# A change to a kernel

A Trainium2 kernel in raw Bass. Each change is traced through the code before it is run; then its result is given, and at the end why.

## The inputs

The reference program's inputs, by name, type and shape:

~~~text
x: float32 [2, 128, 256]
ctx_2048: float32 [2, 2048, 256]
L0_xattn_Wq: float32 [256, 256]
L0_xattn_bq: float32 [256]
L0_xattn_Wkv: float32 [256, 512]
L0_xattn_bkv: float32 [512]
L0_xattn_Wp: float32 [256, 256]
L0_xattn_bp: float32 [256]
L0_attn_qkv_w: float32 [768, 256]
L0_attn_q_norm_w: float32 [256]
L0_attn_k_norm_w: float32 [256]
L0_attn_qk_scale: float32 [256, 2]
L0_attn_qk_offset: float32 [256, 2]
L0_attn_lr_w: float32 [12, 256]
L0_attn_lr_b: float32 [12]
L0_attn_w0: float32 [4, 64, 64]
L0_attn_w1: float32 [4, 64, 64]
L0_attn_w2: float32 [4, 64, 64]
L0_attn_ttt_norm_w: float32 [64]
L0_attn_o_proj_w: float32 [256, 256]
L0_ffn_gate_w: float32 [704, 256]
L0_ffn_up_w: float32 [704, 256]
L0_ffn_down_w: float32 [256, 704]
L0_ffn_gate_s: float32 [704]
L0_ffn_up_s: float32 [704]
L0_ffn_down_s: float32 [256]
~~~

## The kernel

This version passes the check below. Parts that the changes do not touch are left out, as marked.

~~~python
from contextlib import ExitStack
import numpy as np
import concourse.bass as bass
from concourse import mybir
F32 = mybir.dt.float32
BF16 = mybir.dt.bfloat16
FP16 = mybir.dt.float16
I8 = mybir.dt.int8
ALU = mybir.AluOpType
ACT = mybir.ActivationFunctionType
AX = mybir.AxisListType
P = 128
B, S, C = 2, 128, 256
H, HD = 16, 16
KEYS = 2 * 2048
CHUNK = 64
TILES = 2
C2 = C // P
PARTS = 3
ROWS = 2 * PARTS * HD
PAIRS = H // 2
BLKS = KEYS // P
GRP = 4
NGRP = BLKS // GRP
KC = 1024
NKC = KEYS // KC
CB = KC // P
PER = 2 * TILES * NKC
NFW, FD = 4, 64
INTER = 704
IB = 6
LAG_V = 9
SLOTS = [k % 3 for k in range(PER - 1)] + [1]
USED = [next(d for d in range(1, PER) if SLOTS[(k - d) % PER] == SLOTS[k]) for k in range(PER)]
OFF = 1024.0
NEG = -1.0e30
LR_BIAS = float(np.log(np.expm1(0.001)))
ROW_SIZES = [("bkv", 2 * C), ("bq", C), ("bp", C)]
LATE_SIZES = [("qn_w", C), ("kn_w", C), ("qk_scale", 2 * C),
             ("qk_off", 2 * C), ("lr_b", 3 * NFW), ("ttt_w", C), ("down_s", C)]
ROW_AT = {}
# ... lines 42 to 45 left out
NROW = _at
# ... lines 47 to 50 left out
NLATE = _at
TAIL_SEMS = ("oT_ps oT x2_ps var2 rstd2 xn2 xT_ps xT qkv_ps vB_ps ss msq rqk vsb qk rope thf thv sqf ss64 r64 fqk fv "
# ... lines 53 to 55 left out
def perceiver_layer(nc, x, ctxT, Wq, Wkv, Wp, rows, ident, identh, qmask, Wqkv, Wo, W02, W1, W1T, Wgate, Wup,
                    Wdown, late_rows, cols, rope, causal, out):
    with ExitStack() as ctx:
        def sb(name, shape, dt=F32):
            return ctx.enter_context(nc.sbuf_tensor(name, shape, dt))
        def psum(name, shape, dt=F32):
            return ctx.enter_context(nc.psum_tensor(name, shape, dt))
        def sem(name):
            return ctx.enter_context(nc.semaphore(name))
        khatT = sb("khatT", [P, PAIRS, KEYS], BF16)
        work = sb("work", [P, 2, KEYS])
        half = GRP * C
        ctx_in = [work[:, 0, s * 1024:(s + 1) * 1024].rearrange("p (c t) -> p c t", c=C2) for s in range(2)]
        kf = [work[:, 0, 2048 + s * half:2048 + (s + 1) * half] for s in range(2)]
        khat = [work[:, 1, s * half:(s + 1) * half] for s in range(2)]
        krem = [work[:, 1, 2048 + s * half:2048 + (s + 1) * half] for s in range(2)]
        vf = sb("vf", [P, BLKS, C])
        vint = sb("vint", [P, BLKS, C], FP16)
        moff = sb("moff", [P, P], FP16)
        front = sb("front", [P, 2048])
        wkv = front[:, 0:C2 * 2 * C].rearrange("p (c n) -> p c n", c=C2)
        wq = front[:, 1024:1024 + C2 * C].rearrange("p (c n) -> p c n", c=C2)
        kint = front[:, 1536:2048].bitcast(I8).rearrange("p (s k) -> p s k", s=2)
        vsum = front[:].bitcast(FP16).rearrange("p (m c) -> p m c", c=C)
        packed = sb("packed", [P, 2, GRP, H, PARTS, HD], BF16)
        levT = sb("levT", [P, 4, CB, P], FP16)
        v8 = packed[:].rearrange("p s b h a d -> p (s b h a d)").bitcast(I8)[:, 0:BLKS * C].rearrange("p (b c) -> p b c", c=C)
        lev = packed[:].rearrange("p s b h a d -> p (s b h a d)").bitcast(FP16)[:, 0:4 * KC].rearrange("p (s k) -> p s k", s=4)
        wp = sb("wp", [P, C2, C])
        vec = sb("vec", [P, NROW])
        idf = sb("idf", [P, P])
        idb = sb("idb", [P, P], BF16)
        qm = sb("qm", [P, 2])
        xs = sb("xs", [P, TILES, C])
        xn = sb("xn", [P, TILES, C])
        xnT = sb("xnT", [P, C2, TILES * P])
        qf = sb("qf", [P, TILES, C])
        qi = sb("qi", [P, TILES * C], I8)
        qpk = sb("qpk", [P, TILES, H, PARTS, HD], BF16)
        qz = sb("qz", [P, PAIRS, 2, TILES * P], BF16)
        qfT = qf[:].rearrange("p t c -> p (t c)").rearrange("p (c t) -> p c t", c=C2)
        st = sb("st", [P, TILES, 6])
        mv = sb("mv", [P, TILES, 2])
        rstd = sb("rstd", [P, TILES])
        expo = sb("expo", [P, 16])
        kam = sb("kam", [P, 3, GRP * H])
        qam = sb("qam", [P, 3, TILES * H])
        vam = levT[:].rearrange("p s m q -> p (s m q)").bitcast(F32).rearrange("p (g c) -> p g c", g=NGRP)
        vmax = sb("vmax", [P, C])
        vcol = sb("vcol", [P, 2, C2])
        vbc = sb("vbc", [P, 2, C])
        smax = sb("smax", [P, 4, NKC])
        nbias = sb("nbias", [P, 4, NKC])
        ntop = sb("ntop", [P, 4])
        fac = sb("fac", [P, 4, NKC])
        fac255 = sb("fac255", [P, 4, NKC])
        esum = sb("esum", [P, 4, NKC])
        psums = sb("psums", [P, 4, NKC])
        den = sb("den", [P, 4, 2])
        oall = sb("oall", [P, TILES, C])
        lw = vf[:].rearrange("p b c -> p (b c)")
        keysm = khatT[:].rearrange("p j k -> p (j k)").bitcast(F32)
        exps = work[:].rearrange("p s k -> p (s k)")
        spare = vint[:].rearrange("p b c -> p (b c)").bitcast(F32)
        taken = {}
        def take(region, n):
            a = taken.get(id(region), 0)
            taken[id(region)] = a + n
            assert a + n <= region.shape[1], (a + n, region.shape)
            return region[:, a:a + n]
        NQ = 3 * C + 3 * NFW
# ... lines 127 to 158 left out
        PT = take(exps, 2 * H * P)
        kM = take(spare, 2 * 8 * B * S)
        hdn, bq_ = PT[:, 0:IB * 256], PT[:, 2048:2048 + IB * 256]
        small = sb("small", [P, 256])
        psS = psum("psS", [P, 3, KC])
        psT = psS[:, 2, :].rearrange("p (s k) -> p s k", s=2)
        psO = psum("psO", [P, 2, 512])
        kvps = [psS[:, s // 2, 512 * (s % 2):512 * (s % 2) + 512] for s in range(4)]
        x_in, w_in, id_in = sem("x_in"), sem("w_in"), sem("id_in")
        wkv_in, vec_in = sem("wkv_in"), sem("vec_in")
        ctx_sem = [sem("ctx_in0"), sem("ctx_in1")]
        kv_ps, kv_evac = sem("kv_ps"), sem("kv_evac")
        khat_ok, hi_ok, rem_ok, mid_ok, split_ok = (sem(n) for n in ("khat_ok", "hi_ok", "rem_ok", "mid_ok", "split_ok"))
        kT_ps, kT_evac = sem("kT_ps"), sem("kT_evac")
        dve_seq, pool_seq, act_seq = sem("dve_seq"), sem("pool_seq"), sem("act_seq")
        expo_ok, var_ok, rstd_ok, xn_ok = sem("expo_ok"), sem("var_ok"), sem("rstd_ok"), sem("xn_ok")
        xnT_ps, xnT_ok, q_ps, qpk_ok, qT_ps, qz_ok = (sem(n) for n in ("xnT_ps", "xnT_ok", "q_ps", "qpk_ok", "qT_ps", "qz_ok"))
        vmax_ok, vmaxT_ps, vcol_ok, vbc_ps, v8_ok, vint_ok = (sem(n) for n in ("vmax_ok", "vmaxT_ps", "vcol_ok", "vbc_ps", "v8_ok", "vint_ok"))
        s_ps, smax_ok, nbias_ok, exp_ok = sem("s_ps"), sem("smax_ok"), sem("nbias_ok"), sem("exp_ok")
        den_seq = sem("den_seq")
        ntop_ok, fac_ok, fac255_ok, lev_ok = sem("ntop_ok"), sem("fac_ok"), sem("fac255_ok"), sem("lev_ok")
        levT_in = [sem("levT_in%d" % n) for n in range(4)]
        pv_ps, o_ok, vsum_ok, moff_ok, sp_step = (sem(n) for n in ("pv_ps", "o_ok", "vsum_ok", "moff_ok", "sp_step"))
        oall_ok = sem("oall_ok")
        out_done = sem("out_done")
        act_step, pool_step = sem("act_step"), sem("pool_step")
        def row(name):
            a, b = ROW_AT[name]
            return vec[:, a:b]
        def over(ap, n):
            return ap.unsqueeze(2).to_broadcast([ap.shape[0], ap.shape[1], n])
        class Chain:
            def __init__(self, eng, s):
                self.eng, self.s, self.n, self.base = eng, s, 0, 0
            def __call__(self, ins):
                self.n += 1
                ins.then_inc(self.s, 1)
                self.eng.wait_ge(self.s, self.base + self.n)
            def loop(self, i, first, steps):
                self.start, self.steps, self.count = self.n, steps, None
                self.base = (i - first) * steps
            def leave(self, iterations):
                assert self.n - self.start == self.steps, (self.n - self.start)
                self.base, self.n = 0, self.start + self.steps * iterations
        def lrow(name):
            a, b = ROW_AT[name]
            return lvec[:, a:b]
        banks = [psS[:, s // 2, 512 * (s % 2):512 * (s % 2) + 512] for s in range(4)] + \
                [psT[:, 0, :], psT[:, 1, :], psO[:, 0, :], psO[:, 1, :]]
        late_w, late_v = sem("late_w"), sem("late_v")
        L = {n: sem("t_" + n) for n in TAIL_SEMS}
        block = ctx.enter_context(nc.Block())
        @block.sync
        def _(sp):
            sp.dma_start(wkv, Wkv.rearrange("(c p) n -> p c n", p=P)).then_inc(wkv_in, 16)
            def load(i, s):
                g = 2 * i + s
                sp.dma_start(ctx_in[s], ctxT.rearrange("(c p) (g t) -> g p c t", p=P, g=NGRP)[g]).then_inc(ctx_sem[s], 16)
# ... lines 217 to 237 left out
            def turn_levels(j, k):
                n = j * PER + k
                sp.wait_ge(lev_ok, n + 1)
                sp.sem_inc(sp_step, 1)
                if not (isinstance(j, int) and j == 0 and k < 4):
                    sp.wait_ge(pv_ps, n - 3)
                    sp.sem_inc(sp_step, 1)
                sp.dma_start_transpose(levT[:, k % 4, :, :], lev[:, k % 4, :]).then_inc(levT_in[k % 4], 16)
            for k in range(PER):
                turn_levels(0, k)
            with sp.Fori(1, PAIRS) as j:
                for k in range(PER):
                    turn_levels(j, k)
            sp.wait_ge(s_ps, 2 * PER)
            sp.dma_start(lvec, late_rows.to_broadcast([P, NLATE])).then_inc(late_v, 16)
            sp.dma_start(colv, cols).then_inc(late_v, 16)
# ... lines 254 to 261 left out
        def _(pe):
            def project(i, s):
                g = i * 2 + s
                pe.wait_ge(ctx_sem[s], (i + 1) * 16)
                for b in range(GRP):
                    if not (isinstance(i, int) and i == 0 and s == 0):
                        pe.wait_ge(kv_evac, (g - 1) * GRP + (b + 1))
                    for c in range(C2):
                        last = nc.tensor.matmul(kvps[b], ctx_in[s][:, c, b * P:(b + 1) * P], wkv[:, c, :],
                                                start=(c == 0), stop=(c == C2 - 1))
                    last.then_inc(kv_ps, 1)
            def turn_keys(g, s):
                pe.wait_ge(split_ok, g + 1)
                for b in range(GRP):
                    pe.wait_ge(kT_evac, g * GRP + b + 1)
                    bank = psT[0:ROWS, b % 2, :].bitcast(BF16)
                    for j in range(PAIRS):
                        last = nc.tensor.transpose(
                            bank[:, j * P:(j + 1) * P],
                            packed[:, s, b, 2 * j:2 * j + 2, :, :].rearrange("p h a d -> p (h a d)"), idb[:])
                    last.then_inc(kT_ps, 1)
# ... lines 283 to 323 left out
            def scores(j, k):
                n = j * PER + k
                sub, t, c = k // (TILES * NKC), k // NKC % TILES, k % NKC
                if not (isinstance(j, int) and j == 0 and k < 3):
                    pe.wait_ge(exp_ok, n - USED[k] + 1)
                for m in range(2):
                    last = nc.tensor.matmul(psS[:, SLOTS[k], m * 512:(m + 1) * 512],
                                            qz[0:ROWS, j, sub, t * P:(t + 1) * P],
                                            khatT[0:ROWS, j, c * KC + m * 512:c * KC + (m + 1) * 512],
                                            start=True, stop=True)
                last.then_inc(s_ps, 1)
            def values(j, k):
                sub, tile, c = k // (TILES * NKC), k // NKC, k % NKC
                pe.wait_ge(levT_in[k % 4], (j * (PER // 4) + k // 4 + 1) * 16)
                if c == 0 and not (isinstance(j, int) and j == 0 and tile < 2):
                    pe.wait_ge(o_ok, j * (2 * TILES) + tile - 1)
                if isinstance(j, int) and j == 0 and k == 0:
                    pe.wait_ge(vint_ok, NGRP)
# ... lines 342 to 351 left out
                last.then_inc(pv_ps, 1)
            def pair(j, first):
                for k in range(PER):
                    scores(j, k)
                    if k >= LAG_V:
                        values(j, k - LAG_V)
                    elif not first:
                        values(j - 1, k - LAG_V + PER)
# ... lines 360 to 364 left out
            def turn4(dst, src, done):
                for t in range(TILES):
                    for c in range(C2):
                        last = nc.tensor.transpose(dst[:, c * 256 + t * P:c * 256 + (t + 1) * P], src(t, c), idf[:])
                last.then_inc(done, 1)
            def dense(dst, srcT, w, done):
                for t in range(TILES):
                    for c in range(C2):
                        last = nc.tensor.matmul(dst[:, t * C:(t + 1) * C], srcT[:, c, t * P:(t + 1) * P], w[:, c, :],
                                                start=(c == 0), stop=(c == C2 - 1))
                last.then_inc(done, 1)
# ... lines 376 to 433 left out
            def self_scores(t):
                keys = (t + 1) * CHUNK
                for q4 in range(4):
                    for b in range(B):
                        dst = (banks[q4] if t == 1 else banks[q4 // 2][:, (q4 % 2) * 256:(q4 % 2) * 256 + 256])
                        last = nc.tensor.matmul(dst[b * CHUNK:(b + 1) * CHUNK, :],
                                                qaT[:, q4 // 2, t * P + b * CHUNK:t * P + (b + 1) * CHUNK],
                                                kMv[:, q4 // 2, (q4 % 2) * 4:(q4 % 2) * 4 + 4, b, 0:keys],
                                                start=True, stop=True)
                last.then_inc(L["score_ps"], 1)
# ... lines 444 to 527 left out
        def _(dve):
# ... lines 529 to 535 left out
            link(last)
            nc.vector.tensor_scalar(rstd[:], mv[:, :, 1], 1e-5, None, ALU.add).then_inc(var_ok, 1)
            dve.wait_ge(rstd_ok, 1)
            for t in range(TILES):
# ... lines 540 to 543 left out
            def keys(i, s):
                g = i * 2 + s
                for b in range(GRP):
                    dve.wait_ge(kv_ps, g * GRP + b + 1)
                    if b == 0 and not (isinstance(i, int) and i == 0):
                        dve.wait_ge(rem_ok, g - 1)
                    nc.vector.tensor_tensor(kf[s][:, b * C:(b + 1) * C], kvps[b][:, 0:C], row("bkv")[:, 0:C], ALU.add)
                    nc.vector.tensor_tensor(vf[:, bass.ds(g * GRP + b, 1), :], kvps[b][:, C:2 * C].unsqueeze(1),
                                            row("bkv")[:, C:2 * C].unsqueeze(1), ALU.add).then_inc(kv_evac, 1)
                dve.wait_ge(kv_evac, (g + 1) * GRP)
                link(nc.vector.tensor_reduce(kam[:, 0, :], kf[s].rearrange("p (m d) -> p m d", d=HD), AX.X, ALU.max,
                                             apply_absolute_value=True))
                link(nc.vector.tensor_scalar(kam[:, 1, :], kam[:, 0, :], 1.0 / 127.0, 1e-8, ALU.mult, ALU.max))
                link(nc.vector.reciprocal(kam[:, 2, :], kam[:, 1, :]))
                link(nc.vector.tensor_tensor(kint[:, s, :].rearrange("p (m d) -> p m d", d=HD),
                                             kf[s].rearrange("p (m d) -> p m d", d=HD), over(kam[:, 2, :], HD), ALU.mult))
                nc.vector.tensor_tensor(khat[s].rearrange("p (m d) -> p m d", d=HD),
                                        kint[:, s, :].rearrange("p (m d) -> p m d", d=HD),
                                        over(kam[:, 1, :], HD), ALU.mult).then_inc(khat_ok, 1)
                link(nc.vector.tensor_reduce(vam[:, bass.ds(g, 1), :].rearrange("p o f -> p (o f)"), vf[:, bass.ds(g * GRP, GRP), :].rearrange("p b f -> p f b"),
                                             AX.X, ALU.max, apply_absolute_value=True))
            keys(0, 0)
            keys(0, 1)
            dve.wait_ge(q_ps, 1)
            link(nc.vector.tensor_tensor(qf[:], psO[:, 1, :].rearrange("p (t c) -> p t c", t=TILES),
                                         row("bq").unsqueeze(1).to_broadcast([P, TILES, C]), ALU.add))
            qv = qf[:].rearrange("p t (h d) -> p (t h) d", d=HD)
            link(nc.vector.tensor_scalar(qf[:], qf[:], HD ** -0.5, None, ALU.mult))
            link(nc.vector.tensor_reduce(qam[:, 0, :], qv, AX.X, ALU.max, apply_absolute_value=True))
            link(nc.vector.tensor_scalar(qam[:, 1, :], qam[:, 0, :], 1.0 / 127.0, 1e-8, ALU.mult, ALU.max))
            link(nc.vector.reciprocal(qam[:, 2, :], qam[:, 1, :]))
            link(nc.vector.tensor_tensor(qi[:].rearrange("p (m d) -> p m d", d=HD), qv, over(qam[:, 2, :], HD), ALU.mult))
            for a in range(PARTS):
                last = nc.vector.tensor_copy(qpk[:, :, :, a, :].rearrange("p t h d -> p (t h) d"),
                                             qi[:].rearrange("p (m d) -> p m d", d=HD))
            last.then_inc(qpk_ok, 1)
            nc.vector.tensor_tensor(xs[:], xs[:], row("bp").unsqueeze(1).to_broadcast([P, TILES, C]), ALU.add)
            with dve.Fori(1, NGRP // 2) as i:
                link.loop(i, 1, 2 * 5)
                keys(i, 0)
                keys(i, 1)
            link.leave(NGRP // 2 - 1)
            nc.vector.tensor_reduce(vmax[:], vam[:].rearrange("p g f -> p f g"), AX.X, ALU.max).then_inc(vmax_ok, 1)
            dve.wait_ge(vmaxT_ps, 1)
            link(nc.vector.tensor_reduce(vcol[:, 0, :], psO[:, 0, 0:C].rearrange("p (c t) -> p c t", c=C2), AX.X, ALU.max))
            link(nc.vector.tensor_scalar(vcol[:, 0, :], vcol[:, 0, :], 1.0 / 127.0, 1e-8, ALU.mult, ALU.max))
            nc.vector.reciprocal(vcol[:, 1, :], vcol[:, 0, :]).then_inc(vcol_ok, 1)
            dve.wait_ge(vbc_ps, 1)
            link(nc.vector.tensor_copy(vbc[:], psO[:, 1, :].rearrange("p (k c) -> p k c", k=2)))
            def score_max(j, k):
                n = j * PER + k
                sub, t, c = k // (TILES * NKC), k // NKC % TILES, k % NKC
                dve.wait_ge(s_ps, n + 1)
                nc.vector.tensor_reduce(smax[:, k // NKC, c:c + 1], psS[:, SLOTS[k], :], AX.X, ALU.max).then_inc(smax_ok, 1)
                dve.wait_ge(smax_ok, n + 1)
                h = j * 2 + sub
                nc.vector.tensor_scalar(nbias[:, k // NKC, c:c + 1], smax[:, k // NKC, c:c + 1],
                                        qam[:, 1, bass.ds(h + t * H, 1)], -1.0, ALU.mult, ALU.mult).then_inc(nbias_ok, 1)
                if c == NKC - 1:
                    dve.wait_ge(nbias_ok, n + 1)
                    nc.vector.tensor_reduce(ntop[:, k // NKC:k // NKC + 1], nbias[:, k // NKC, :], AX.X,
                                            ALU.min).then_inc(ntop_ok, 1)
            def factors(j, tile):
                T = j * (2 * TILES) + tile
                dve.wait_ge(fac_ok, T + 1)
                nc.vector.tensor_scalar(fac255[:, tile, :], fac[:, tile, :], 255.0, None, ALU.mult).then_inc(fac255_ok, 1)
                dve.wait_ge(fac255_ok, T + 1)
                nc.vector.tensor_tensor(psums[:, tile, :], fac255[:, tile, :], esum[:, tile, :], ALU.mult).then_inc(den_seq, 1)
                dve.wait_ge(den_seq, T * 3 + 1)
                nc.vector.tensor_reduce(den[:, tile, 0:1], psums[:, tile, :], AX.X, ALU.add).then_inc(den_seq, 1)
                dve.wait_ge(den_seq, T * 3 + 2)
                nc.vector.reciprocal(den[:, tile, 1:2], den[:, tile, 0:1]).then_inc(den_seq, 1)
            def normalise(j, tile):
                T = j * (2 * TILES) + tile
                sub, t = tile // TILES, tile % TILES
                dve.wait_ge(pv_ps, (T + 1) * NKC)
                dve.wait_ge(den_seq, T * 3 + 3)
                nc.vector.tensor_scalar(oall[:, t, bass.ds(j * 2 * HD + sub * HD, HD)], psO[:, tile % 2, 0:HD],
                                        den[:, tile, 1:2], None, ALU.mult).then_inc(o_ok, 1)
            LAG_N = LAG_V + NKC
            def pair(j, first):
                for k in range(PER):
                    score_max(j, k)
                    if first and k < NGRP:
                        nc.vector.tensor_tensor(v8[:, k * GRP:(k + 1) * GRP, :], vf[:, k * GRP:(k + 1) * GRP, :],
                                                vbc[:, 1:2, :].to_broadcast([P, GRP, C]), ALU.mult).then_inc(v8_ok, 1)
                    if k % NKC == 0:
                        if k >= NKC:
                            factors(j, k // NKC - 1)
                        elif not first:
                            factors(j - 1, 2 * TILES - 1)
                    if k % NKC == LAG_N % NKC:
                        if k >= LAG_N:
                            normalise(j, (k - LAG_N) // NKC)
                        elif not first:
                            normalise(j - 1, (k - LAG_N + PER) // NKC)
            dve.wait_ge(kT_ps, BLKS)
            pair(0, True)
            with dve.Fori(1, PAIRS) as j:
                pair(j, False)
            factors(PAIRS - 1, 2 * TILES - 1)
            for k in range(PER, PER + LAG_V + 1):
                if k % NKC == LAG_N % NKC:
                    normalise(PAIRS - 1, (k - LAG_N) // NKC)
            dve.wait_ge(o_ok, H * TILES)
            nc.vector.tensor_tensor(oall[:], oall[:], vbc[:, 0:1, :].to_broadcast([P, TILES, C]), ALU.mult).then_inc(oall_ok, 1)
            TT, TS, STT = nc.vector.tensor_tensor, nc.vector.tensor_scalar, nc.vector.scalar_tensor_tensor
            def norm(n):
                for t in range(TILES):
                    last = nc.vector.bn_stats(st[:, t, :], xs[:, t, :])
                link(last)
                for t in range(TILES):
                    last = nc.vector.bn_aggr(mv[:, t, :], st[:, t, :])
                link(last)
                TS(rstd[:], mv[:, :, 1], 1e-5, None, ALU.add).then_inc(L["var%d" % n], 1)
                dve.wait_ge(L["rstd%d" % n], 1)
                for t in range(TILES):
                    last = TS(xn[:, t, :], xs[:, t, :], mv[:, t, 0:1], rstd[:, t:t + 1], ALU.subtract, ALU.mult)
                last.then_inc(L["xn%d" % n], 1)
# ... lines 663 to 669 left out
            link(TS(msq, msq, 1.0 / C, 1e-6, ALU.mult, ALU.add))
            dve.sem_inc(L["msq"], 1)
            dve.wait_ge(L["rqk"], 1)
            for t in range(TILES):
# ... lines 674 to 681 left out
            link(TT(ft, ft, per_tile(lrow("qk_off")), ALU.add))
            dve.sem_inc(L["thf"], 1)
            dve.wait_ge(L["thv"], 1)
            link(STT(fv, thv, 1.0, vT0, ALU.add, ALU.mult))
            TS(fv, fv, 0.5, None, ALU.mult).then_inc(L["fv"], 1)
            z, az, sp_ = small[:, 56:68], small[:, 68:80], small[:, 80:92]
            link(TT(z, banks[4][:, C:NQ - 2 * C], lrow("lr_b"), ALU.add))
            link(TS(z, z, LR_BIAS, None, ALU.add))
            link(TS(az, z, -1.0, None, ALU.mult))
            link(TT(az, az, z, ALU.max))
            dve.sem_inc(L["ls1"], 1)
            dve.wait_ge(L["thf"], 2)
            link(STT(f, th, 1.0, f, ALU.add, ALU.mult))
            dve.sem_inc(L["sqf"], 1)
            dve.wait_ge(L["sqf"], 2)
            link(nc.vector.tensor_reduce(r64, th.rearrange("p (m d) -> p m d", d=FD), AX.X, ALU.add))
            link(TS(r64, r64, 4e-12, None, ALU.add))
            dve.sem_inc(L["ss64"], 1)
            dve.wait_ge(L["r64"], 1)
            fm = f.rearrange("p (m d) -> p m d", d=FD)
# ... lines 702 to 704 left out
            for m in range(0, 8, 2):
                for half in range(2):
                    last = TS(kMv[:, half, m].rearrange("p b t c -> p t b c"),
                              banks[1][:, half * 256:(half + 1) * 256].rearrange("p (t b c) -> p t b c", t=TILES, b=B),
                              colv[:, 2 * IB + m:2 * IB + m + 1], None, ALU.mult)
                last.then_inc(L["kM"], 1)
            dve.wait_ge(L["fT_ps"], 1)
            link(nc.vector.tensor_copy(fT[:, 0:4, :].rearrange("p w t -> p (w t)"), banks[2]))
            nc.vector.tensor_copy(fT[:, 4:8, :].rearrange("p w t -> p (w t)"), banks[3]).then_inc(L["fT"], 1)
            dve.wait_ge(L["ls3"], 1)
            link(TS(z, z, 0.0, None, ALU.max))
            link(TT(z, z, sp_, ALU.add))
            lr = z.rearrange("p (k h) -> p k h", k=3)
# ... lines 718 to 736 left out
            def shift(t):
                keys = (t + 1) * CHUNK
                e = (exs[:, 1024:3072] if t == 1 else exs[:, 0:1024]).rearrange("p (h s) -> p h s", h=H)
                ps = psS[:].rearrange("p a k -> p (a k)")[:, 0:H * keys].rearrange("p (h s) -> p h s", h=H)
                mask = caus[:, P - keys:P].unsqueeze(1).to_broadcast([P, H, keys])
                mx = small[:, 96 + t * H:96 + (t + 1) * H]
                link(STT(e, ps, HD ** -0.5, mask, ALU.mult, ALU.add))
                dve.sem_inc(L["shifted"], 1)
                link(nc.vector.tensor_reduce(mx, e, AX.X, ALU.max))
                TT(e, e, over(mx, keys), ALU.subtract).then_inc(L["ls4"], 1)
# ... lines 747 to 763 left out
            for n, t in enumerate((1, 0)):
                dve.wait_ge(L["exps"], n + 1)
                e = (exs[:, 1024:3072] if t == 1 else exs[:, 0:1024]).rearrange("p (h s) -> p h s", h=H)
                link(nc.vector.tensor_reduce(sums[:, t * H:(t + 1) * H], e, AX.X, ALU.add))
            link(nc.vector.reciprocal(sums, sums))
            orr = small[:, 128:136]
            dve.wait_ge(L["osq"], 1)
            link(nc.vector.tensor_reduce(orr, osq.rearrange("p (m d) -> p m d", d=FD), AX.X, ALU.add))
            link(TS(orr, orr, 1.0 / FD, 1e-6, ALU.mult, ALU.add))
            dve.sem_inc(L["oss"], 1)
            dve.wait_ge(L["orr"], 1)
            om = ott.rearrange("p (m d) -> p m d", d=FD)
# ... lines 776 to 801 left out
        def _(act):
            def hi_mid(g, s):
                act.wait_ge(khat_ok, g + 1)
                if not (isinstance(g, int) and g < 2):
                    act.wait_ge(kT_ps, (g - 1) * GRP)
                part = lambda a: packed[:, s, :, :, a, :].rearrange("p b h d -> p (b h) d")
                nc.scalar.activation(part(0), khat[s].rearrange("p (m d) -> p m d", d=HD), ACT.Copy).then_inc(hi_ok, 1)
                act.wait_ge(rem_ok, g + 1)
                nc.scalar.activation(part(1), krem[s].rearrange("p (m d) -> p m d", d=HD), ACT.Copy).then_inc(mid_ok, 1)
            def keep_keys(g):
                for b in range(GRP):
                    act.wait_ge(kT_ps, g * GRP + b + 1)
                    act.sem_inc(act_step, 1)
                    nc.scalar.activation(khatT[0:ROWS, :, bass.ds(g * (GRP * P) + b * P, P)],
                                         psT[0:ROWS, b % 2, :].bitcast(BF16).rearrange("p (j t) -> p j t", j=PAIRS),
                                         ACT.Copy).then_inc(kT_evac, 1)
            hi_mid(0, 0)
# ... lines 819 to 822 left out
            for t in range(TILES):
                for sub in range(2):
                    last = nc.scalar.activation(qz[0:ROWS, :, sub, t * P:(t + 1) * P],
                                                psT[0:ROWS, t, :].bitcast(BF16).rearrange("p (j q) -> p j q", j=PAIRS),
                                                ACT.Copy, scale=qm[0:ROWS, sub:sub + 1])
                last.then_inc(kT_evac, 1)
            with act.Fori(1, NGRP // 2) as i:
                for s in range(2):
                    keep_keys(i * 2 + s - 2)
                    hi_mid(i * 2 + s, s)
            for g in range(NGRP - 2, NGRP):
                keep_keys(g)
            def exponentials(j, k):
                n = j * PER + k
                sub, t, c = k // (TILES * NKC), k // NKC % TILES, k % NKC
                tile = k // NKC
                act.wait_ge(nbias_ok, n + 1)
                if not (isinstance(j, int) and j == 0 and k < 2 * NKC):
                    act.wait_ge(lev_ok, n - 2 * NKC + 1)
                act.sem_inc(act_step, 1)
                nc.scalar.activation(work[:, tile % 2, c * KC:(c + 1) * KC], psS[:, SLOTS[k], :], ACT.Exp,
                                     bias=nbias[:, tile, c:c + 1],
                                     scale=qam[:, 1, bass.ds(j * 2 + sub + t * H, 1)],
                                     accum_out=esum[:, tile, c:c + 1]).then_inc(exp_ok, 1)
                if c == NKC - 1:
                    act.wait_ge(ntop_ok, j * (2 * TILES) + tile + 1)
                    nc.scalar.activation(fac[:, tile, :], nbias[:, tile, :], ACT.Exp, bias=ntop[:, tile:tile + 1],
                                         scale=-1.0).then_inc(fac_ok, 1)
            def pair(j, first):
                for k in range(PER):
                    exponentials(j, k)
                    if first and k < NGRP:
                        act.wait_ge(v8_ok, k + 1)
                        nc.scalar.activation(vint[:, k * GRP:(k + 1) * GRP, :], v8[:, k * GRP:(k + 1) * GRP, :],
                                             ACT.Copy).then_inc(vint_ok, 1)
            pair(0, True)
            with act.Fori(1, PAIRS) as j:
                pair(j, False)
            A = nc.scalar.activation
            chain = Chain(act, act_seq)
            flat = lambda ap: ap.rearrange("p c t -> p (c t)")
            act.wait_ge(L["oT_ps"], 1)
            A(flat(qfT), banks[0], ACT.Copy).then_inc(L["oT"], 1)
            act.wait_ge(L["xT_ps"], 1)
            A(flat(xnT[:]), banks[0], ACT.Copy).then_inc(L["xT"], 1)
            act.wait_ge(L["qkv_ps"], 1)
            for t in range(TILES):
                for w in range(2):
                    A(th[:, (t * 2 + w) * 256:(t * 2 + w + 1) * 256], banks[2 + t][:, w * 256:(w + 1) * 256], ACT.Square,
                      accum_out=small[:, t * 2 + w:t * 2 + w + 1]).then_inc(L["ss"], 1)
            act.wait_ge(L["qkv_ps"], 2)
            A(vT0, banks[4][:, 0:C], ACT.Copy).then_inc(L["vsb"], 1)
            A(thv, banks[4][:, 0:C], ACT.Tanh, scale=0.5).then_inc(L["thv"], 1)
            act.wait_ge(L["vB_ps"], 1)
            A(vB.rearrange("p b c -> p (b c)"), banks[6], ACT.Copy).then_inc(L["vBs"], 1)
            act.wait_ge(L["ss"], 4)
            act.wait_ge(L["thf"], 1)
            A(th, f, ACT.Tanh, scale=0.5).then_inc(L["thf"], 1)
            act.wait_ge(L["sqf"], 1)
            A(th, f, ACT.Square).then_inc(L["sqf"], 1)
            act.wait_ge(L["ls1"], 1)
            chain(A(small[:, 68:80], small[:, 68:80], ACT.Exp, scale=-1.0))
            A(small[:, 80:92], small[:, 68:80], ACT.Ln, bias=1.0).then_inc(L["ls3"], 1)
            act.wait_ge(L["qkT_ps"], 1)
            A(qaT.rearrange("p f t -> p (f t)"), banks[0], ACT.Copy).then_inc(L["qaT"], 1)
            kMv = kM.rearrange("p (f m b t c) -> p f m b t c", f=2, m=8, b=B, t=TILES)
            act.wait_ge(L["kM"], 4)
            for m in range(1, 8, 2):
                for half in range(2):
                    last = A(kMv[:, half, m].rearrange("p b t c -> p t b c"),
                             banks[1][:, half * 256:(half + 1) * 256].rearrange("p (t b c) -> p t b c", t=TILES, b=B),
                             ACT.Copy, scale=colv[:, 2 * IB + m:2 * IB + m + 1])
                last.then_inc(L["kM"], 1)
            byp = lambda ap: ap.rearrange("p (j a e) -> p a j e", j=2, a=2)
            act.wait_ge(L["g_ps"], 1)
            A(byp(t1), psT[:, :, 0:256].rearrange("p a (j k) -> p a j k", j=2)[:, :, :, 0:FD], ACT.Tanh,
              scale=0.5).then_inc(L["tg"], 1)
            A(byp(dsb), psT[:, :, 256:384].rearrange("p a (j e) -> p a j e", j=2), ACT.Copy).then_inc(L["dsb"], 1)
            for t in range(TILES):
                act.wait_ge(*((L["g_ps"], 2) if t == 0 else (L["q1_ps"], 1)))
                if t == 1:
                    act.wait_ge(L["ls4"], 1)
                    A(exs[:, 1024:3072], exs[:, 1024:3072], ACT.Exp).then_inc(L["exps"], 1)
                A(byp(thq[:, t * C:(t + 1) * C]),
                  psO[:, :, t * 256:(t + 1) * 256].rearrange("p a (j k) -> p a j k", j=2)[:, :, :, 0:FD], ACT.Tanh,
                  scale=0.5).then_inc(L["tq"], 1)
            act.wait_ge(L["ls4"], 2)
            A(exs[:, 0:1024], exs[:, 0:1024], ACT.Exp).then_inc(L["exps"], 1)
            act.wait_ge(L["hqT_ps"], 1)
            A(hqT.rearrange("p t j k -> p (t j k)"), banks[2], ACT.Copy).then_inc(L["hqT"], 1)
# ... lines 913 to 926 left out
            hs = small[:, 136:142]
            chain(A(hs, colv[:, 0:IB], ACT.Copy, scale=0.5))
            act.wait_ge(L["bq"], 1)
            act.wait_ge(L["x3T_ps"], 1)
            A(flat(xnT[:]), banks[0], ACT.Copy).then_inc(L["x3T"], 1)
            for k in range(IB):
                act.wait_ge(L["gu_ps"], k + 1)
                A(bq_[:, k * 256:(k + 1) * 256], banks[1 + k][:, 256:512], ACT.Copy, scale=small[:, 142 + k:143 + k])
                A(hdn[:, k * 256:(k + 1) * 256], banks[1 + k][:, 0:256], ACT.Tanh, scale=hs[:, k:k + 1]).then_inc(L["thg"], 1)
        @block.gpsimd
        def _(pool):
            nc.gpsimd.memset(expo[:], -0.5).then_inc(expo_ok, 1)
            pool.wait_ge(expo_ok, 1)
            pool.wait_ge(var_ok, 1)
            nc.gpsimd.tensor_tensor(rstd[:], rstd[:], expo[:, 0:TILES], ALU.pow).then_inc(rstd_ok, 1)
            def remainders(g, s):
                v = lambda ap: ap.rearrange("p (m d) -> p m d", d=HD)
                part = lambda a: packed[:, s, :, :, a, :].rearrange("p b h d -> p (b h) d")
                pool.wait_ge(hi_ok, g + 1)
                if not (isinstance(g, int) and g < 2):
                    pool.wait_ge(split_ok, g - 1)
                nc.gpsimd.tensor_tensor(v(krem[s]), v(khat[s]), part(0), ALU.subtract).then_inc(rem_ok, 1)
                pool.wait_ge(mid_ok, g + 1)
                nc.gpsimd.tensor_tensor(part(2), v(krem[s]), part(1), ALU.subtract).then_inc(split_ok, 1)
            for g in range(2):
                remainders(g, g)
            with pool.Fori(1, NGRP // 2) as i:
                for s in range(2):
                    remainders(i * 2 + s, s)
            nc.gpsimd.memset(moff[:], -OFF).then_inc(moff_ok, 1)
            for g in range(NGRP):
                pool.wait_ge(vint_ok, g + 1)
                two = vint[:, g * GRP:(g + 1) * GRP, :].rearrange("p (m two) c -> p two m c", two=2)
                nc.gpsimd.tensor_tensor(vsum[:, g * (GRP // 2):(g + 1) * (GRP // 2), :], two[:, 0], two[:, 1],
                                        ALU.add).then_inc(vsum_ok, 1)
            pool.wait_ge(vsum_ok, NGRP)
            pool.wait_ge(vint_ok, NGRP)
            def pair(j, first):
                for k in range(PER):
                    n = j * PER + k
                    tile, c = k // NKC, k % NKC
                    if c == 0:
                        pool.wait_ge(fac255_ok, j * (2 * TILES) + tile + 1)
                    if not (first and k < 4):
                        pool.wait_ge(levT_in[k % 4], (j * (PER // 4) + k // 4) * 16)
                    pool.sem_inc(pool_step, 1)
                    nc.gpsimd.tensor_scalar(lev[:, k % 4, :], work[:, tile % 2, c * KC:(c + 1) * KC],
                                            fac255[:, tile, c:c + 1], OFF, ALU.mult, ALU.add).then_inc(lev_ok, 1)
            pair(0, True)
            with pool.Fori(1, PAIRS) as j:
                pair(j, False)
            G = nc.gpsimd.tensor_tensor
            pow_ = ALU.pow
            chain = Chain(pool, pool_seq)
            pool.wait_ge(L["var2"], 1)
            G(rstd[:], rstd[:], expo[:, 0:TILES], pow_).then_inc(L["rstd2"], 1)
            pool.wait_ge(L["msq"], 1)
            G(small[:, 0:4], small[:, 0:4], expo[:, 0:4], pow_).then_inc(L["rqk"], 1)
            pool.wait_ge(L["qk"], 1)
            v = lambda ap: ap.rearrange("p (t m d) -> p t m d", t=TILES, d=HD)
            x1, x2 = v(qk)[:, :, :, 0:8], v(qk)[:, :, :, 8:16]
# ... lines 988 to 994 left out
            G(v(qkr)[:, :, :, 8:16], a, b_, ALU.add).then_inc(L["rope"], 1)
            pool.wait_ge(L["ss64"], 1)
            G(small[:, 8:24], small[:, 8:24], expo[:, 0:16], pow_).then_inc(L["r64"], 1)
            pool.wait_ge(L["oss"], 1)
            G(small[:, 128:136], small[:, 128:136], expo[:, 0:8], pow_).then_inc(L["orr"], 1)
            chain(G(small[:, 142:148], colv[:, 0:IB], colv[:, IB:2 * IB], ALU.mult))
            nc.gpsimd.tensor_scalar(small[:, 142:148], small[:, 142:148], 0.5, 0.0, ALU.mult, ALU.add).then_inc(L["bq"], 1)
            pool.wait_ge(L["var3"], 1)
            G(rstd[:], rstd[:], expo[:, 0:TILES], pow_).then_inc(L["rstd3"], 1)
def kernel(**inputs):
# ... lines 1005 to 1008 left out
    rows = np.concatenate([
        i["L0_xattn_bkv"], i["L0_xattn_bq"], i["L0_xattn_bp"]])[None]
    late_rows = np.concatenate([i[pre + "q_norm_w"], i[pre + "k_norm_w"],
        i[pre + "qk_scale"].T.ravel(), i[pre + "qk_offset"].T.ravel(), i[pre + "lr_b"],
        np.tile(i[pre + "ttt_norm_w"], NFW), i["L0_ffn_down_s"]])[None]
# ... lines 1014 to 1023 left out
    freq = 1.0 / np.float32(500000.0) ** (np.arange(HD // 2, dtype=np.float32) / np.float32(HD // 2))
    angle = np.arange(S, dtype=np.float32)[:, None] * freq[None, :].astype(np.float32)
    rope = np.stack([np.cos(angle), np.sin(angle)]).astype(np.float32)
    rope = np.tile(rope.reshape(2, TILES, CHUNK, HD // 2).transpose(2, 0, 1, 3), (B, 1, 1, 1))
    own = np.where(np.arange(CHUNK)[:, None] >= np.arange(CHUNK)[None, :], 0.0, NEG).astype(np.float32)
    causal = np.tile(np.concatenate([np.zeros_like(own), own], axis=1), (B, 1))
    arrays = {
# ... lines 1031 to 1044 left out
    args = {n: nc.dram_tensor("in_" + n, a.shape, mybir.dt.from_np(a.dtype), kind="ExternalInput").ap()
            for n, a in arrays.items()}
    args["out"] = nc.dram_tensor("out_0", (B, S, C), F32, kind="ExternalOutput").ap()
# ... lines 1048 to 1051 left out
~~~

## The check

Each version is built for the chip and then run in the instruction-level simulator with its race detector on. The run must end, and the outputs must be finite and agree with the reference within bounds. A version can fail by a data race, a semaphore race, a deadlock, NaN or inf, wrong values, a read of memory that it has not written, or a refusal by the build. The simulator fills memory that was never written with NaN and refuses most reads of bytes that still belong to an earlier tile.

## Change 1, to the kernel above

~~~diff
--- before.py
+++ after.py
@@ -81,6 +81,7 @@
         levT = sb("levT", [P, 4, CB, P], FP16)
         v8 = packed[:].rearrange("p s b h a d -> p (s b h a d)").bitcast(I8)[:, 0:BLKS * C].rearrange("p (b c) -> p b c", c=C)
         lev = packed[:].rearrange("p s b h a d -> p (s b h a d)").bitcast(FP16)[:, 0:4 * KC].rearrange("p (s k) -> p s k", s=4)
+        unused = packed[:].rearrange("p s b h a d -> p (s b h a d)")[:, 4 * KC:6 * KC]
         wp = sb("wp", [P, C2, C])
         vec = sb("vec", [P, NROW])
         idf = sb("idf", [P, P])
@@ -104,7 +105,6 @@
         vmax = sb("vmax", [P, C])
         vcol = sb("vcol", [P, 2, C2])
         vbc = sb("vbc", [P, 2, C])
-        smax = sb("smax", [P, 4, NKC])
         nbias = sb("nbias", [P, 4, NKC])
         ntop = sb("ntop", [P, 4])
         fac = sb("fac", [P, 4, NKC])
@@ -174,8 +174,8 @@
         expo_ok, var_ok, rstd_ok, xn_ok = sem("expo_ok"), sem("var_ok"), sem("rstd_ok"), sem("xn_ok")
         xnT_ps, xnT_ok, q_ps, qpk_ok, qT_ps, qz_ok = (sem(n) for n in ("xnT_ps", "xnT_ok", "q_ps", "qpk_ok", "qT_ps", "qz_ok"))
         vmax_ok, vmaxT_ps, vcol_ok, vbc_ps, v8_ok, vint_ok = (sem(n) for n in ("vmax_ok", "vmaxT_ps", "vcol_ok", "vbc_ps", "v8_ok", "vint_ok"))
-        s_ps, smax_ok, nbias_ok, exp_ok = sem("s_ps"), sem("smax_ok"), sem("nbias_ok"), sem("exp_ok")
-        den_seq = sem("den_seq")
+        s_ps, nbias_ok, exp_ok = sem("s_ps"), sem("nbias_ok"), sem("exp_ok")
+        den_ok, inv_ok, dve_step = sem("den_ok"), sem("inv_ok"), sem("dve_step")
         ntop_ok, fac_ok, fac255_ok, lev_ok = sem("ntop_ok"), sem("fac_ok"), sem("fac255_ok"), sem("lev_ok")
         levT_in = [sem("levT_in%d" % n) for n in range(4)]
         pv_ps, o_ok, vsum_ok, moff_ok, sp_step = (sem(n) for n in ("pv_ps", "o_ok", "vsum_ok", "moff_ok", "sp_step"))
@@ -573,6 +573,7 @@
             link(nc.vector.tensor_scalar(qam[:, 1, :], qam[:, 0, :], 1.0 / 127.0, 1e-8, ALU.mult, ALU.max))
             link(nc.vector.reciprocal(qam[:, 2, :], qam[:, 1, :]))
             link(nc.vector.tensor_tensor(qi[:].rearrange("p (m d) -> p m d", d=HD), qv, over(qam[:, 2, :], HD), ALU.mult))
+            nc.vector.tensor_scalar(qam[:, 0, :], qam[:, 1, :], -1.0, None, ALU.mult)
             for a in range(PARTS):
                 last = nc.vector.tensor_copy(qpk[:, :, :, a, :].rearrange("p t h d -> p (t h) d"),
                                              qi[:].rearrange("p (m d) -> p m d", d=HD))
@@ -594,30 +595,26 @@
                 n = j * PER + k
                 sub, t, c = k // (TILES * NKC), k // NKC % TILES, k % NKC
                 dve.wait_ge(s_ps, n + 1)
-                nc.vector.tensor_reduce(smax[:, k // NKC, c:c + 1], psS[:, SLOTS[k], :], AX.X, ALU.max).then_inc(smax_ok, 1)
-                dve.wait_ge(smax_ok, n + 1)
-                h = j * 2 + sub
-                nc.vector.tensor_scalar(nbias[:, k // NKC, c:c + 1], smax[:, k // NKC, c:c + 1],
-                                        qam[:, 1, bass.ds(h + t * H, 1)], -1.0, ALU.mult, ALU.mult).then_inc(nbias_ok, 1)
-                if c == NKC - 1:
-                    dve.wait_ge(nbias_ok, n + 1)
-                    nc.vector.tensor_reduce(ntop[:, k // NKC:k // NKC + 1], nbias[:, k // NKC, :], AX.X,
-                                            ALU.min).then_inc(ntop_ok, 1)
-            def factors(j, tile):
-                T = j * (2 * TILES) + tile
-                dve.wait_ge(fac_ok, T + 1)
-                nc.vector.tensor_scalar(fac255[:, tile, :], fac[:, tile, :], 255.0, None, ALU.mult).then_inc(fac255_ok, 1)
-                dve.wait_ge(fac255_ok, T + 1)
-                nc.vector.tensor_tensor(psums[:, tile, :], fac255[:, tile, :], esum[:, tile, :], ALU.mult).then_inc(den_seq, 1)
-                dve.wait_ge(den_seq, T * 3 + 1)
-                nc.vector.tensor_reduce(den[:, tile, 0:1], psums[:, tile, :], AX.X, ALU.add).then_inc(den_seq, 1)
-                dve.wait_ge(den_seq, T * 3 + 2)
-                nc.vector.reciprocal(den[:, tile, 1:2], den[:, tile, 0:1]).then_inc(den_seq, 1)
+                if not (isinstance(j, int) and j == 0 and k < 2):
+                    dve.wait_ge(nbias_ok, n - 1)
+                dve.sem_inc(dve_step, 1)
+                nc.vector.tensor_scalar(unused[:, k % 2 * KC:(k % 2 + 1) * KC], psS[:, SLOTS[k], :], qam[:, 0, bass.ds(j * 2 + sub + t * H, 1)], None,
+                                        ALU.mult, ALU.min, accum_out=nbias[:, k // NKC, c:c + 1]).then_inc(nbias_ok, 1)
+            def top(j, tile):
+                dve.wait_ge(nbias_ok, j * PER + (tile + 1) * NKC)
+                nc.vector.tensor_reduce(ntop[:, tile:tile + 1], nbias[:, tile, :], AX.X, ALU.min).then_inc(ntop_ok, 1)
+            def row_sum(j, tile):
+                dve.wait_ge(fac_ok, j * (2 * TILES) + tile + 1)
+                nc.vector.scalar_tensor_tensor(psums[:, tile, :], fac[:, tile, :], 255.0, esum[:, tile, :], ALU.mult,
+                                               ALU.mult, accum_out=den[:, tile, 0:1]).then_inc(den_ok, 1)
+            def inverse(j, tile):
+                dve.wait_ge(den_ok, j * (2 * TILES) + tile + 1)
+                nc.vector.reciprocal(den[:, tile, 1:2], den[:, tile, 0:1]).then_inc(inv_ok, 1)
             def normalise(j, tile):
                 T = j * (2 * TILES) + tile
                 sub, t = tile // TILES, tile % TILES
                 dve.wait_ge(pv_ps, (T + 1) * NKC)
-                dve.wait_ge(den_seq, T * 3 + 3)
+                dve.wait_ge(inv_ok, T + 1)
                 nc.vector.tensor_scalar(oall[:, t, bass.ds(j * 2 * HD + sub * HD, HD)], psO[:, tile % 2, 0:HD],
                                         den[:, tile, 1:2], None, ALU.mult).then_inc(o_ok, 1)
             LAG_N = LAG_V + NKC
@@ -627,11 +624,11 @@
                     if first and k < NGRP:
                         nc.vector.tensor_tensor(v8[:, k * GRP:(k + 1) * GRP, :], vf[:, k * GRP:(k + 1) * GRP, :],
                                                 vbc[:, 1:2, :].to_broadcast([P, GRP, C]), ALU.mult).then_inc(v8_ok, 1)
-                    if k % NKC == 0:
-                        if k >= NKC:
-                            factors(j, k // NKC - 1)
-                        elif not first:
-                            factors(j - 1, 2 * TILES - 1)
+                    step = {0: top, 2: row_sum, 3: inverse}.get(k % NKC)
+                    if step and k >= NKC:
+                        step(j, k // NKC - 1)
+                    elif step and not first:
+                        step(j - 1, 2 * TILES - 1)
                     if k % NKC == LAG_N % NKC:
                         if k >= LAG_N:
                             normalise(j, (k - LAG_N) // NKC)
@@ -641,7 +638,9 @@
             pair(0, True)
             with dve.Fori(1, PAIRS) as j:
                 pair(j, False)
-            factors(PAIRS - 1, 2 * TILES - 1)
+            top(PAIRS - 1, 2 * TILES - 1)
+            row_sum(PAIRS - 1, 2 * TILES - 1)
+            inverse(PAIRS - 1, 2 * TILES - 1)
             for k in range(PER, PER + LAG_V + 1):
                 if k % NKC == LAG_N % NKC:
                     normalise(PAIRS - 1, (k - LAG_N) // NKC)
@@ -844,13 +843,17 @@
                                      bias=nbias[:, tile, c:c + 1],
                                      scale=qam[:, 1, bass.ds(j * 2 + sub + t * H, 1)],
                                      accum_out=esum[:, tile, c:c + 1]).then_inc(exp_ok, 1)
-                if c == NKC - 1:
-                    act.wait_ge(ntop_ok, j * (2 * TILES) + tile + 1)
-                    nc.scalar.activation(fac[:, tile, :], nbias[:, tile, :], ACT.Exp, bias=ntop[:, tile:tile + 1],
-                                         scale=-1.0).then_inc(fac_ok, 1)
+            def factors(j, tile):
+                act.wait_ge(ntop_ok, j * (2 * TILES) + tile + 1)
+                nc.scalar.activation(fac[:, tile, :], nbias[:, tile, :], ACT.Exp, bias=ntop[:, tile:tile + 1],
+                                     scale=-1.0).then_inc(fac_ok, 1)
             def pair(j, first):
                 for k in range(PER):
                     exponentials(j, k)
+                    if k % NKC == 0 and k >= NKC:
+                        factors(j, k // NKC - 1)
+                    elif k % NKC == 0 and not first:
+                        factors(j - 1, 2 * TILES - 1)
                     if first and k < NGRP:
                         act.wait_ge(v8_ok, k + 1)
                         nc.scalar.activation(vint[:, k * GRP:(k + 1) * GRP, :], v8[:, k * GRP:(k + 1) * GRP, :],
@@ -858,6 +861,7 @@
             pair(0, True)
             with act.Fori(1, PAIRS) as j:
                 pair(j, False)
+            factors(PAIRS - 1, 2 * TILES - 1)
             A = nc.scalar.activation
             chain = Chain(act, act_seq)
             flat = lambda ap: ap.rearrange("p c t -> p (c t)")
@@ -966,7 +970,11 @@
                     n = j * PER + k
                     tile, c = k // NKC, k % NKC
                     if c == 0:
-                        pool.wait_ge(fac255_ok, j * (2 * TILES) + tile + 1)
+                        T = j * (2 * TILES) + tile
+                        pool.wait_ge(fac_ok, T + 1)
+                        nc.gpsimd.tensor_scalar(fac255[:, tile, :], fac[:, tile, :], 255.0, 1.0, ALU.mult,
+                                                ALU.mult).then_inc(fac255_ok, 1)
+                        pool.wait_ge(fac255_ok, T + 1)
                     if not (first and k < 4):
                         pool.wait_ge(levT_in[k % 4], (j * (PER // 4) + k // 4) * 16)
                     pool.sem_inc(pool_step, 1)
~~~

### Trace

1. Hunks in diff order.
- `unused`: bf16 view of `packed`, elements 4096 to 6143.
- `smax` is dropped. `smax_ok` and `den_seq` go; `den_ok`, `inv_ok`, `dve_step` arrive.
- `qam[:, 0, :]` is rewritten as minus `qam[:, 1, :]`.
- `score_max` becomes one `tensor_scalar` with `accum_out` into `nbias`, reading `psS` slots. `factors` on VectorE splits into `row_sum` and `inverse`, and `top` takes the `ntop` reduction out of `score_max`; `normalise` waits on `inv_ok`.
- The VectorE schedule runs the three at k%4 = 0, 2, 3; tail calls follow.
- ScalarE's `fac` activation moves one exponential later, with a tail call.
- GpSimd now computes `fac255` from `fac`.

2. Does `unused` overlap a live view? `packed` has 2*4*16*3*16 = 6144 bf16 elements, 12288 bytes. `lev` covers 4*1024 FP16, bytes 0 to 8191. `v8` covers 32*256 bytes, also 0 to 8191. `unused` is bytes 8192 to 12287, two slots of 1024 elements. These were key parts before. `dve.wait_ge(kT_ps, BLKS)` precedes `pair(0, True)`; 32 increments mean every key transpose is done, and each followed `split_ok`, hence GpSimd's subtraction and ScalarE's copies. Nothing printed reads `unused`. Closed by that wait.

3. Can two writes to one `unused` slot meet? The slot is k%2, and PER = 16 is even, so parity continues over pairs. Step n waits `nbias_ok` for n-1, so increments of steps 0 to n-2 have landed. n=2 waits 1; j=1, k=0 waits 15; n=127 waits 126. n=0 and 1 have no predecessor. `dve_step` has no waiter and only separates waits from the instruction.

4. Is the new instruction legal and right? Its input is fp32 PSUM, its output SBUF bf16, its scalar a [P,1] fp32 pointer and its accumulator fp32 SBUF; one PSUM tensor input is within the Trainium skill's PSUM rule, and its VectorE page names `tensor_scalar` with an accumulator output. With `ALU.min` as second operation and no second scalar, the intended result is min(-scale*s) = -scale*max(s), the old `nbias`. The Trainium skill does not say how the builder takes a missing second scalar, so a residue stays. If the minimum came from bf16-rounded values, `nbias` would still be used alike in the exponential and in `fac`, so the shift nearly cancels.

5. Is `qam[:, 0, :]` written in time? Its old reader, the scaling into `qam[:, 1, :]` and the reciprocal chain are linked before it. The new write carries no increment. Later VectorE instructions are linked with waits all through `keys` in the loop; the skill gives VectorE as strict FIFO, with a flush between ops and stale reads confined to a directly following op. The reader in `score_max` is dozens of waited instructions later. The line stands before the loop, so `link.loop(i, 1, 2 * 5)` keeps its ten: five links per `keys`. Indices j*2+sub+t*16 reach 31 of 32.

6. Are `psS` slots released correctly? ScalarE waits `nbias_ok` n+1, posted by the instruction that read the slot; PE waits `exp_ok` before overwriting. USED for k=0 is 4 (k=12), for k=1 is 2, for k=2 is 4, for k=15 is 2, otherwise 3. The VectorE reader of a slot always finishes before ScalarE's reader does. No bank opens early.

7. Is `nbias` overwritten while ScalarE's later `fac` activation reads it? `fac` for tile 0 of pair j is issued after exponential k=4. `row_sum(j, 0)` at VectorE step 6 waits `fac_ok` T+1, so that read is over. `nbias[:, 0, 0]` is rewritten sixteen steps after its previous write. For tile 3, `row_sum` comes at k=2 of pair j+1 and the rewrite at k=12. The per-chunk bias reads end by `exp_ok`, at most four steps back, through `s_ps`. Closed. `ntop` has the same cover.

8. `top` reads four chunks: it waits `nbias_ok` for j*16+(tile+1)*4, for tile 0 value 4, tile 3 value 16, the last 128. Its position after step k=0 of the next tile overwrites only the next tile's cell. `fac` waits `ntop_ok` T+1, hence all chunks are visible.

9. `row_sum` reads `fac` and `esum`. `fac_ok` is posted by an activation issued after all four exponentials of the tile, on an engine that the skill gives as strict FIFO. The tail tile 3 uses the same `fac_ok`, 32. Operands are [P,4], both in SBUF starting at partition 0, so the two-quadrant hang does not arise. The argument order matches the printed `STT(e, ps, HD ** -0.5, mask, ...)`. The result wanted is the sum of 255*fac*esum; the skill does not state the accumulator's operation for this form, a second residue. `inverse` waits `den_ok` T+1 and `normalise` waits `inv_ok` T+1. Tile 0: inverse at step 7, normalise at 13; the next inverse is at step 23, after the old reader.

10. Is `fac` overwritten early? ScalarE's `factors(j+1, tile)` waits `ntop_ok`, which VectorE posts after `inverse(j, tile)` waited for `row_sum`. GpSimd's read is older too: the exponential before it, at n=(j+1)*16+tile*4+4, waited `lev_ok` n-7, so lev n-8 is done, later than `fac255(j, tile)`. `esum` is rewritten only after `nbias_ok` n+1, posted behind `row_sum`. Closed.

11. GpSimd `fac255`: writer and only reader now share the engine, and each core keeps its own partitions. `pool.wait_ge(fac255_ok, T + 1)` orders write before reads. The earlier `lev` readers of that tile are twelve instructions back, and the next write waits `fac_ok`, which follows exponentials that waited their `lev_ok`. SBUF operands only, so legal. VectorE no longer needs `fac255`.

12. Can the new waits cycle? First pair: ScalarE step 4 needs `top` at VectorE step 4, which needs only `nbias_ok` 4. VectorE step 6 needs that `fac`; ScalarE reaching it needs `v8_ok` up to 4, all issued by VectorE step 3. GpSimd needs all eight `vint_ok`, given at ScalarE step 7. Exponential 8 needs `lev_ok` 1, which needs fac 0 from step 4. Middle: PE step n runs values n-9, whose lev needs `fac` issued by ScalarE no later than step n-5. Normalise of tile 0 at step 13 needs `pv_ps` 4, from PE step 12. Last: exponential 127 needs `lev_ok` 120, tile 29's, with `fac` issued at exponential 120. After the loop VectorE runs `top`, ScalarE `factors`, then `row_sum`, `inverse`; normalise follows at k=17, 21, 25. No cycle.

13. Each changed semaphore has one incrementing engine: `nbias_ok`, `den_ok`, `inv_ok` VectorE, `fac_ok` ScalarE, `fac255_ok` GpSimd. No printed wait names a removed one. Parts of kernel and values are left out; nothing there is guessed. Space shrinks by `smax`.

14. Weighing: no fault follows. The riskiest new access is the scratch write into `unused`, closed by `dve.wait_ge(kT_ps, BLKS)` and `dve.wait_ge(nbias_ok, n - 1)`. The residue is the two accumulator forms, by build refusal first and wrong values second. The forecast is a pass.

Verdict before the run: it passes the check (chance of passing: 84 in 100).

### Result

The version passed the check.

## Why change 1 passed

A near version failed with a data race:

~~~text
RaceCondition: Single-core race (core 0)
WRITE(packed) without proper synchronization with prior op WRITE(packed) which is DVE instruction #136, but this WRITE is only synchronized with DVE instructions through #135.
Prior Instruction I-2705 : DVE TensorScalarPtr out=[dt.bfloat16@packed_set+4096:[[6144, 128], [1, 1024]], dt.float32@nbias_set:[[16, 128], [1, 1]]] in=[dt.float32@psS_set:[[3072, 128], [1, 1024]], dt.float32@qam_set:[[96, 128], [1, 1]]] op0=AluOpType.mult reverse0=False op1=AluOpType.min reverse1=False apply_transpose=False is_tensor_scalar_addr=False is_scalar_tensor_tensor=False is_tensor_tensor_scan=False negate_second_output=False  update:S[nbias_ok]++1
[cut]
~~~

From that version to this one:

~~~diff
--- before.py
+++ after.py
@@ -82,5 +82,5 @@
         v8 = packed[:].rearrange("p s b h a d -> p (s b h a d)").bitcast(I8)[:, 0:BLKS * C].rearrange("p (b c) -> p b c", c=C)
         lev = packed[:].rearrange("p s b h a d -> p (s b h a d)").bitcast(FP16)[:, 0:4 * KC].rearrange("p (s k) -> p s k", s=4)
-        unused = packed[:].rearrange("p s b h a d -> p (s b h a d)")[:, 4 * KC:5 * KC]
+        unused = packed[:].rearrange("p s b h a d -> p (s b h a d)")[:, 4 * KC:6 * KC]
         wp = sb("wp", [P, C2, C])
         vec = sb("vec", [P, NROW])
@@ -596,6 +596,8 @@
                 sub, t, c = k // (TILES * NKC), k // NKC % TILES, k % NKC
                 dve.wait_ge(s_ps, n + 1)
+                if not (isinstance(j, int) and j == 0 and k < 2):
+                    dve.wait_ge(nbias_ok, n - 1)
                 dve.sem_inc(dve_step, 1)
-                nc.vector.tensor_scalar(unused, psS[:, SLOTS[k], :], qam[:, 0, bass.ds(j * 2 + sub + t * H, 1)], None,
+                nc.vector.tensor_scalar(unused[:, k % 2 * KC:(k % 2 + 1) * KC], psS[:, SLOTS[k], :], qam[:, 0, bass.ds(j * 2 + sub + t * H, 1)], None,
                                         ALU.mult, ALU.min, accum_out=nbias[:, k // NKC, c:c + 1]).then_inc(nbias_ok, 1)
             def top(j, tile):
~~~

`score_max` now writes a bf16 result that nothing printed reads, because only `accum_out` is wanted. That scratch could most easily break: all 128 steps write it, and `then_inc` alone orders no later step.

The near version had one slot, `[:, 4 * KC:5 * KC]`, and no wait on `nbias_ok` before the write. Its message names a DVE write to `packed_set+4096`, 1024 elements long, as the prior write, and says the later write is synchronized only through #135. The later instruction is cut off. It is likely the next step's write to that slot, since `v8` and `lev` end at byte 8192, where `unused` begins.

Here the slot is `k % 2` and `dve.wait_ge(nbias_ok, n - 1)` precedes the write. That value is met once steps 0 to n-2 have finished, so the slot's last writer is done, while step n-1 owns the other slot. PER is even, so parity holds across pairs. The chain through `s_ps` and `exp_ok` mostly reaches back three or four steps, so it would not cover n-2; two slots without the wait were not run.

The rule, proper synchronization between overlapping writes even when both are VectorE's, comes from the message. The Trainium skill's VectorE page measures only stale reads there. Against older key parts, `dve.wait_ge(kT_ps, BLKS)` protects the region.

The trace in hindsight. The forecast was right. Step 3 decided it: it asked whether two writes can meet in one slot and closed that with the `nbias_ok` wait; its values 1, 15 and 126 recount correctly.

One side count is false. Step 11 says the earlier `lev` readers of a tile are "twelve instructions back"; twelve `lev` instructions and three `fac255` instructions lie between, so the last reader is sixteen back. The conclusion stands. Step 4 misplaces a source: the VectorE page speaks only of an op that also writes out its accumulator, and it is the SBUF and PSUM pages that name `tensor_scalar` in that form.

The pass settles the two residues of steps 4 and 9 for the build and the simulator: `ALU.min` with a missing second scalar, and the accumulator of `scalar_tensor_tensor`. It settles neither for the chip. Steps 2, 5 and 12 lean on lines that are left out: the calls of `turn_keys`, the making of `link` and the rest of `values`.

To carry over. When a fused instruction with `accum_out` brings a discarded main output, treat that scratch as a real buffer: for each slot, check that a wait before the write covers the slot's previous write, even on the same engine.
